# Second-layer pipeline of the two-layer GNN kernel: which cross-engine waits guard the reuse of the PL banks and of Gh, lrt, vv, avh and lr

A Trainium2 kernel in raw Bass, reviewed for correctness before it was run.

## The reference

~~~python
import numpy as np
import jax
import jax.numpy as jnp
def _softmax(x, axis=-1):
    return jax.nn.softmax(x, axis=axis)
def _gelu(x):
    return jax.nn.gelu(x, approximate=True)
def _silu(x):
    return jax.nn.silu(x)
def _sigmoid(x):
    return jax.nn.sigmoid(x)
def _layernorm(x, axis=-1, eps=1e-05):
    m = jnp.mean(x, axis=axis, keepdims=True)
    v = jnp.var(x, axis=axis, keepdims=True)
    return (x - m) / jnp.sqrt(v + eps)
def _scatter_add(tgt, idx, src, axis=0):
    return tgt.at[idx].add(src)
def _segment_sum(src, seg, n):
    return jax.ops.segment_sum(src, seg, n)
kernel_name = 'mk_adj_preln_d2_adj_r2_a92edd'
def setup_inputs(seed: int=0):
    np.random.seed(seed)
    _w = jnp.asarray
    def _rec_inputs():
        import jax
        import jax.numpy as jnp
        _gk = jax.random.key(seed)
        x = 7.22e-05 + 1 * jax.random.normal(jax.random.fold_in(_gk, 1), (16, 512, 128), jnp.float32)
        _a = jax.random.bernoulli(jax.random.fold_in(_gk, 2), 0.0078125, (512, 512))
        _a = jnp.logical_or(_a, jnp.swapaxes(_a, -1, -2))
        _a = jnp.logical_or(_a, jnp.eye(512, dtype=bool))
        _af = _a.astype(jnp.float32)
        _af = _af * jax.random.uniform(jax.random.fold_in(_gk, 3), (512, 512), jnp.float32, 0.05, 0.000976562)
        adj = _af
        return (x, adj)
    x, adj = _rec_inputs()
    def _L0_gnn_setup():
        import jax, jax.numpy as jnp
        import numpy as np
        N_STEPS = 8
        SPATIAL_SCALE = 1.0
        key = jax.random.key(seed)
        ks = jax.random.split(key, 6)
        B, N, D = (32, 512, 128)
        x = jax.random.normal(ks[0], (B, N, D), dtype=jnp.float32)
        adj_mx = jax.random.uniform(ks[1], (N, N), dtype=jnp.float32) / N
        alpha_train = jnp.ones((N,), dtype=jnp.float32)
        w = jnp.eye(D, dtype=jnp.float32) + 0.01 * jax.random.normal(ks[2], (D, D), dtype=jnp.float32)
        d = jax.random.uniform(ks[3], (D,), dtype=jnp.float32)
        fc_in_w = jax.random.normal(ks[4], (D, D), dtype=jnp.float32) * (1.0 / np.sqrt(D))
        fc_in_b = jnp.zeros((D,), dtype=jnp.float32)
        return {'x': x, 'adj_mx': adj_mx, 'alpha_train': alpha_train, 'w': w, 'd': d, 'fc_in_w': fc_in_w, 'fc_in_b': fc_in_b, 'vt': 0}
    _L0_gnn_all = _L0_gnn_setup()
    _L0_gnn_in = {k: v for k, v in _L0_gnn_all.items() if k in ('alpha_train', 'w', 'd', 'fc_in_w', 'fc_in_b')}
    del _L0_gnn_all
    def _L1_gnn_setup():
        import jax, jax.numpy as jnp
        import numpy as np
        BT, N, D, HEADS, E = (512, 64, 128, 4, 256)
        LRELU_SLOPE = 0.2
        EPS = 1e-08
        key = jax.random.key(seed)
        ks = jax.random.split(key, 8)
        d = D
        return {'H': jax.random.normal(ks[0], (BT, N, d), jnp.float32), 'W_lin': jax.random.normal(ks[1], (d, d), jnp.float32) / np.sqrt(d).astype(np.float32), 'W_val': jax.random.normal(ks[2], (d, d), jnp.float32) / np.sqrt(d).astype(np.float32), 'a': jax.random.normal(ks[3], (HEADS, d // HEADS), jnp.float32), 'W_out': jax.random.normal(ks[4], (d, d), jnp.float32) / np.sqrt(d).astype(np.float32), 'A0': jax.random.uniform(ks[5], (N, N), jnp.float32), 'src': jax.random.randint(ks[6], (E,), 0, N, jnp.int32), 'dst': jax.random.randint(ks[7], (E,), 0, N, jnp.int32)}
    _L1_gnn_all = _L1_gnn_setup()
    _L1_gnn_in = {k: v for k, v in _L1_gnn_all.items() if k in ('W_lin', 'W_val', 'a', 'W_out', 'src', 'dst')}
    del _L1_gnn_all
    return {'x': x, 'adj': adj, 'L0_gnn_alpha_train': _L0_gnn_in['alpha_train'], 'L0_gnn_w': _L0_gnn_in['w'], 'L0_gnn_d': _L0_gnn_in['d'], 'L0_gnn_fc_in_w': _L0_gnn_in['fc_in_w'], 'L0_gnn_fc_in_b': _L0_gnn_in['fc_in_b'], 'L1_gnn_W_lin': _L1_gnn_in['W_lin'], 'L1_gnn_W_val': _L1_gnn_in['W_val'], 'L1_gnn_a': _L1_gnn_in['a'], 'L1_gnn_W_out': _L1_gnn_in['W_out'], 'L1_gnn_src': _L1_gnn_in['src'], 'L1_gnn_dst': _L1_gnn_in['dst']}
def reference(x, adj, L0_gnn_alpha_train, L0_gnn_w, L0_gnn_d, L0_gnn_fc_in_w, L0_gnn_fc_in_b, L1_gnn_W_lin, L1_gnn_W_val, L1_gnn_a, L1_gnn_W_out, L1_gnn_src, L1_gnn_dst):
    import jax
    import jax.numpy as jnp
    def _L0_gnn_ref(x, adj_mx, alpha_train, w, d, fc_in_w, fc_in_b, vt):
        import jax, jax.numpy as jnp
        import numpy as np
        N_STEPS = 8
        SPATIAL_SCALE = 1.0
        x0 = jax.lax.stop_gradient(x)
        h = jnp.einsum('bnd,ed->bne', x, fc_in_w) + fc_in_b
        alph = jax.nn.sigmoid(alpha_train)[:, None]
        d_clamped = jnp.clip(d, 0.0, 1.0)
        w_eff = w * d_clamped @ w.T
        dt = jnp.float32(SPATIAL_SCALE / N_STEPS)
        def euler_step(h, _):
            ax = jnp.einsum('nm,bmd->bnd', adj_mx, h)
            f = alph * 0.5 * (ax - h) + h @ w_eff - h + x0
            return (h + dt * f, None)
        h, _ = jax.lax.scan(euler_step, h, None, length=N_STEPS)
        return h
    def _L1_gnn_ref(H, W_lin, W_val, a, W_out, A0, src, dst):
        import jax, jax.numpy as jnp
        import numpy as np
        BT, N, D, HEADS, E = (512, 64, 128, 4, 256)
        LRELU_SLOPE = 0.2
        EPS = 1e-08
        bt, n, d = H.shape
        h, dh = a.shape
        Xq = (H @ W_lin.T).reshape(bt, n, h, dh)
        Xv = (H @ W_val.T).reshape(bt, n, h, dh)
        Qs = Xq[:, src]
        Kt = Xq[:, dst]
        e = jnp.einsum('behd,hd->beh', jax.nn.leaky_relu(Qs + Kt, LRELU_SLOPE), a)
        e = e + jnp.log(A0[src, dst] + EPS)[None, :, None]
        e_t = e.transpose(1, 0, 2)
        m = jax.ops.segment_max(e_t, src, num_segments=n)
        ex = jnp.exp(e_t - m[src])
        denom = jax.ops.segment_sum(ex, src, num_segments=n)
        attn = ex / denom[src]
        Vt = Xv[:, dst].transpose(1, 0, 2, 3)
        Y = jax.ops.segment_sum(attn[..., None] * Vt, src, num_segments=n)
        Y = Y.transpose(1, 0, 2, 3).reshape(bt, n, d)
        return Y @ W_out.T
    h = jnp.maximum(_layernorm(x, axis=-1), 0.0)
    x = x + _L0_gnn_ref(h, adj, L0_gnn_alpha_train, L0_gnn_w, L0_gnn_d, L0_gnn_fc_in_w, L0_gnn_fc_in_b, 0)
    h = jnp.maximum(_layernorm(x, axis=-1), 0.0)
    x = x + _L1_gnn_ref(h, L1_gnn_W_lin, L1_gnn_W_val, L1_gnn_a, L1_gnn_W_out, adj, L1_gnn_src, L1_gnn_dst)
    return x
_drawn_inputs = setup_inputs
def setup_inputs(seed=0):
    import zlib
    import numpy as np
    out = dict(_drawn_inputs(seed))
    spreads = {'L0_gnn_alpha_train': (1.0, 0.2), 'L0_gnn_fc_in_b': (0.0, 0.1)}
    factors = {}
    for name, (base, spread) in spreads.items():
        noise = np.random.default_rng([zlib.crc32(name.encode()), seed]).standard_normal(out[name].shape)
        drawn = base * np.exp(spread * noise) if base else spread * noise
        out[name] = jnp.asarray(drawn.astype(out[name].dtype))
    for name, factor in factors.items():
        out[name] = (out[name] * factor).astype(out[name].dtype)
    return out
~~~

## The kernel before

This version passed the check below.

Parts that the change does not touch are left out, as marked.

~~~python
from contextlib import ExitStack
from math import comb
import concourse.bass as bass
from concourse import mybir
ALU = mybir.AluOpType
ACT = mybir.ActivationFunctionType
AX_X = mybir.AxisListType.X
F32 = mybir.dt.float32
F32R = mybir.dt.float32r
I32 = mybir.dt.int32
U32 = mybir.dt.uint32
P = 128
STEPS = 8
DT = 1.0 / STEPS
POW = 3
LN_EPS = 1e-5
LOG_EPS = 1e-8
SLOPE = 0.2
FAR = -1e30
LEAST = -3e38
def gnn_two_layers(nc, x, adj, alpha, w, d, fc_w, fc_b, W_lin, W_val, a, W_out, src, dst, out):
    B, N, D = x.shape
    E = src.shape[0]
    HEADS, DH = a.shape
    NT = N // P
    ET = E // P
    GB = 4
    NG = B // GB
    W = GB * D
    GH = GB * HEADS
    BLOCKS = (STEPS + POW) // POW
    assert D == P and N == NT * P and E == 2 * P and NT == 4 and BLOCKS == 3 and W == 512
    with ExitStack() as ctx:
        def sb(name, shape, dt=F32, where=ctx):
            return where.enter_context(nc.sbuf_tensor(name, shape, dt))
        def sem(name):
            return ctx.enter_context(nc.semaphore(name))
        X = sb("X", [P, NG, GB, NT, D])
        MT = [sb(f"MT{j}_{k}", [P, NT, N], F32R) for j in (1, 2, 3) for k in ("hi", "lo")]
# ... lines 40 to 42 left out
        TB = sb("TB", [P, NT, D])
# ... lines 44 to 73 left out
        with ExitStack() as early:
            A = sb("A", [P, NT, N], F32, early)
# ... lines 76 to 118 left out
        def ztk(k):
            return zt[:, k * D:(k + 1) * D] if k < STEPS else feat[:, 3, :]
        def ccols(i):
            return small[:, 22 + POW * i:22 + POW * (i + 1)]
        bank = [ctx.enter_context(nc.psum_tensor(f"bank{i}", [P, 512], F32)) for i in range(8)]
        PV, PZ, PA, PL = bank[0:2], bank[2:4], bank[4:6], bank[6:8]
        names = """ld_adj ld_alpha ld_w ld_stack ld_cols ld_idx ld_l1 iota_done
# ... lines 126 to 129 left out
            x0_t x0_hi x0_lo v_mm v_hi v_lo z_mm z_hi z_lo a1_mm a1_sum c_hi c_lo a2_mm a2_out
            ln2_step ln2_var ln2_std h_t h_hi h_lo g_mm g_hi g_lo u_mm u_t u_lr q_mm q_cp e_mm
            soft_step e_shift e_exp attn_ready bc_mm av_f av_hi av_lo y_mm y_hi y_lo s_mm s_out stored
            """.split()
        S = type("Semaphores", (), {n: sem(n) for n in names})
# ... lines 135 to 137 left out
        def xg(g, b=None, t=None):
            v = X[:, bass.ds(g, 1), :, :, :]
            if t is None:
                return v[:, :, b, :, :].rearrange("p o t d -> p (o t) d")
            if b is None:
                return v[:, :, :, t, :].rearrange("p o b d -> p (o b) d")
            return v[:, :, b, t, :].rearrange("p o d -> p (o d)")
        def ht(t):
            return (lrt if t % 2 else xt)[:, :]
        def part(t):
            return slice(t * P, (t + 1) * P)
        block = ctx.enter_context(nc.Block())
        @block.sync
        def _(sp):
# ... lines 152 to 165 left out
            with sp.Fori(0, NG) as g:
                sp.wait_ge(S.s_out, g * NT + NT)
                sp.dma_start(out_d[bass.ds(g, 1)].rearrange("o p b t d -> (o p) b t d"),
                             X[:, bass.ds(g, 1), :, :, :].rearrange("p o b t d -> p (o b) t d")).then_inc(S.stored, 16)
# ... lines 170 to 188 left out
        def _(pe):
# ... lines 190 to 199 left out
            def setup_power(i):
                if i == 1:
                    pe.wait_ge(S.ld_stack, 32)
                    pe.wait_ge(S.r_sb, 3)
                else:
                    pe.wait_ge(S.st_sb, i - 1)
                pe.matmul(PZ[1][:, 0:2 * D + 1], R, stack[:, i - 1, :], start=True, stop=True).then_inc(S.st_mm, 1)
# ... lines 207 to 233 left out
            def setup_bias():
# ... lines 235 to 238 left out
                for j, parts in enumerate(([onesr[:, :]], [M1h, M1l], [M2h, M2l])):
                    for m in parts:
                        for t in range(NT if j else 1):
                            rhs = m[:, t, :] if j else onesr[:, :]
                            mm = pe.matmul(PL[0][:, :], rowsel[:, j, :], rhs, start=(n == 0), stop=(n == 4 * NT))
                            n += 1
# ... lines 245 to 264 left out
                for s in range(2):
                    for t in range(ET):
                        mm = pe.matmul(PL[0][:, s * E:(s + 1) * E], ecolb[:, s, t, :], perm[:, t, :], start=(t == 0), stop=(t == ET - 1))
                for r in range(ET):
                    for t in range(ET):
                        mm = pe.matmul(PL[1][:, 2 * r:2 * r + 2], perm[:, t, part(r)], colf[:, t, :], start=(t == 0), stop=(t == ET - 1))
                mm.then_inc(S.ed_mm, 1)
            def setup_logs():
                pe.wait_ge(S.ed_log, 2)
                for t in range(ET):
                    mm = pe.matmul(PL[0][0:GH, part(t)], logb[:, t, :], ident[:, :], start=True, stop=True)
                mm.then_inc(S.lg_mm, 1)
            def powers(g, b):
                n = g * GB + b
                pe.wait_ge(S.x0_lo, n + 1)
                xs = b % 2
                for j in range(POW):
                    i = g * (GB * POW) + (b * POW + j)
                    o = PV[(b * POW + j) % 2]
                    first = type(g) is int and g == 0 and b == 0
                    if not (first and j < 2):
                        pe.wait_ge(S.v_lo, i - 1)
                    if first and j < 2:
                        pe.wait_ge(S.mt_lo, 3 * NT)
                    for t in range(NT):
                        if j == 0:
                            pe.matmul(o[:, part(t)], x0h[:, xs, t, :], identr[:, :], start=True, stop=False)
                            mm = pe.matmul(o[:, part(t)], x0l[:, xs, t, :], identr[:, :], start=False, stop=True)
                        else:
                            mh, ml = (M1h, M1l) if j == 1 else (M2h, M2l)
                            mm = product(o[:, :], x0h[:, xs, t, :], x0l[:, xs, t, :], mh[:, t, :], ml[:, t, :],
                                         t == 0, t == NT - 1)
                    mm.then_inc(S.v_mm, 1)
            def blocks(g, b):
                for t in range(NT):
                    i = g * (GB * NT) + (b * NT + t)
                    if t == 0:
                        pe.wait_ge(S.v_lo, g * (GB * POW) + (b * POW + POW))
                    if type(g) is int and g == 0 and b == 0 and t < 2:
                        pe.wait_ge(S.zk_lo, STEPS + 1)
                    else:
                        pe.wait_ge(S.z_lo, i - 1)
                    o = PZ[t % 2][:, 0:BLOCKS * D]
                    for j in range(POW):
                        mm = product(o, Vh[:, b % 2, j, part(t)], Vl[:, b % 2, j, part(t)], Zh[:, j, :], Zl[:, j, :],
                                     j == 0, j == POW - 1)
                    mm.then_inc(S.z_mm, 1)
            def cube(g, t, stage):
                if stage == 1:
                    if t == 0:
                        pe.wait_ge(S.z_lo, g * (GB * NT) + GB * NT)
                        if not (type(g) is int and g == 0):
                            pe.wait_ge(S.av_f, g * 2)
                    if t >= 2:
                        pe.wait_ge(S.a1_sum, g * NT + (t - 1))
                    bh, bl = B2h, B2l
                else:
                    if t == 0:
                        pe.wait_ge(S.c_lo, g * NT + NT)
                    if t >= 2:
                        pe.wait_ge(S.a2_out, g * NT + (t - 1))
                    bh, bl = Ch, Cl
                for m in range(NT):
                    mm = product(PA[t % 2][:, :], M3h[:, m, part(t)], M3l[:, m, part(t)], bh[:, m, :], bl[:, m, :],
                                 m == 0, m == NT - 1)
                mm.then_inc(S.a1_mm if stage == 1 else S.a2_mm, 1)
            def gather(g, b):
                if b == 0:
                    pe.wait_ge(S.h_lo, g * NT + NT)
                if b < 2:
                    pe.wait_ge(S.s_out, g * NT)
                elif b == 2:
                    pe.wait_ge(S.u_lr, g * 2 + 1)
                else:
                    pe.wait_ge(S.q_cp, g * 2 + 1)
                o = PL[b % 2][:, :]
                for t in range(NT):
                    pe.matmul(o, Ch[:, t, part(b)], gat[:, t, :], start=(t == 0), stop=False)
                    mm = pe.matmul(o, Cl[:, t, part(b)], gat[:, t, :], start=False, stop=(t == NT - 1))
                mm.then_inc(S.g_mm, 1)
            def project(g, p):
                pe.wait_ge(S.g_lo, g * GB + (2 * p + 2))
                product(PL[0][:, :], linh[:, :], linl[:, :], Gh[:, :, 0:E], Gl[:, :, 0:E], True, True).then_inc(S.u_mm, 1)
                product(PL[1][:, :], valh[:, :], vall[:, :], Gh[:, :, E:2 * E], Gl[:, :, E:2 * E], True, True).then_inc(S.q_mm, 1)
            def scores(g, p):
                pe.wait_ge(S.u_lr, g * 2 + (p + 1))
                if p == 0:
                    pe.wait_ge(S.a2_out, g * NT + NT)
                for b in range(2 * p, 2 * p + 2):
                    mm = pe.matmul(PA[0][0:GH, 0:E], apad[:, b, :], lr[:, (b % 2) * E:(b % 2 + 1) * E],
                                   start=(b == 0), stop=(b == GB - 1))
                mm.then_inc(S.e_mm, 1)
            def spread(g, p):
                if p == 0:
                    pe.wait_ge(S.attn_ready, g + 1)
                for b in range(2 * p, 2 * p + 2):
                    mm = pe.matmul(PA[1 - p][:, (b % 2) * E:(b % 2 + 1) * E], sel[:, b, :], sm[1][:, :], start=True, stop=True)
                mm.then_inc(S.bc_mm, 1)
            def project_out(g, p):
                pe.wait_ge(S.av_lo, g * 2 + (p + 1))
                if p == 0:
                    pe.wait_ge(S.u_lr, g * 2 + 2)
                    pe.wait_ge(S.q_cp, g * 2 + 2)
                for t in range(ET):
                    for b in range(2 * p, 2 * p + 2):
                        mm = product(PL[t][:, part(b)], avh[:, b % 2, part(t)], avl[:, b % 2, part(t)],
                                     outh[:, :], outl[:, :], True, True)
                mm.then_inc(S.y_mm, 1)
            def scatter(g, t):
                if t == 0:
                    pe.wait_ge(S.y_lo, g * ET + ET)
                if t >= 2:
                    pe.wait_ge(S.s_out, g * NT + (t - 1))
                for r in range(ET):
                    pe.matmul(PL[t % 2][:, :], scat[:, r, part(t)], Gh[:, r, :], start=(r == 0), stop=False)
                    mm = pe.matmul(PL[t % 2][:, :], scat[:, r, part(t)], Gl[:, r, :], start=False, stop=(r == ET - 1))
                mm.then_inc(S.s_mm, 1)
            def first_body():
                powers(0, 0)
                powers(0, 1)
                setup_z()
                blocks(0, 0)
                powers(0, 2)
                setup_bias()
                blocks(0, 1)
                powers(0, 3)
                setup_edges()
                blocks(0, 2)
                blocks(0, 3)
                setup_logs()
                pe.wait_ge(S.ed_done, 2)
                for stage in (1, 2):
                    for t in range(NT):
                        cube(0, t, stage)
            def body(g):
                l = g - 1
                powers(g, 0)
                powers(g, 1)
                gather(l, 0)
                gather(l, 1)
                blocks(g, 0)
                project(l, 0)
                powers(g, 2)
# ... lines 408 to 430 left out
                    cube(g, t, 2)
            setup_features()
            setup_power(1)
            setup_transposes()
            for i in range(2, STEPS + 1):
                setup_power(i)
            setup_square(2, M1h, M1l)
            setup_weights()
            setup_square(3, M2h, M2l)
            first_body()
            with pe.Fori(1, NG - 1) as g:
                body(g)
            body(NG - 1)
            l = NG - 1
            for p in range(2):
                gather(l, 2 * p)
                gather(l, 2 * p + 1)
                project(l, p)
                scores(l, p)
            for p in range(2):
                spread(l, p)
                project_out(l, p)
            for t in range(NT):
                scatter(l, t)
        @block.scalar
        def _(act):
            def copy(o, i):
                return act.activation(o, i, ACT.Copy)
            def x0_round(g, b):
                n = g * GB + b
                act.wait_ge(S.x0_t, n + 1)
                if not (type(g) is int and g == 0 and b < 2):
                    act.wait_ge(S.v_mm, n * POW - POW)
                act.activation(x0h[:, b % 2, :, :].rearrange("p t d -> p (t d)"), xt[:, :], ACT.Relu).then_inc(S.x0_hi, 1)
            def powers(g, b):
                n = g * GB + b
                for j in range(POW):
                    act.wait_ge(S.v_mm, g * (GB * POW) + (b * POW + j + 1))
                    if j == 0 and not (type(g) is int and g == 0 and b < 2):
                        act.wait_ge(S.z_mm, n * NT - NT)
                    copy(Vh[:, b % 2, j, :], PV[(b * POW + j) % 2][:, :]).then_inc(S.v_hi, 1)
            def blocks(g, b):
                for t in range(NT):
                    act.wait_ge(S.z_mm, g * (GB * NT) + (b * NT + t + 1))
                    if b == 0 and t == 0:
                        if type(g) is int and g == 0:
                            act.wait_ge(S.mt_mm, 3 * NT)
                            act.wait_ge(S.tb_step, 2)
                            act.wait_ge(S.zt_done, 1)
                        else:
                            act.wait_ge(S.c_lo, g * NT)
                            act.wait_ge(S.a1_mm, g * NT)
                    copy(B1[:, t, part(b)], PZ[t % 2][:, D:2 * D])
                    copy(B2h[:, t, part(b)], PZ[t % 2][:, 2 * D:3 * D]).then_inc(S.z_hi, 1)
            def middle(g, t):
                act.wait_ge(S.a1_sum, g * NT + (t + 1))
                if t == 0 and not (type(g) is int and g == 0):
                    act.wait_ge(S.g_mm, g * GB)
                copy(Ch[:, t, :], B1[:, t, :]).then_inc(S.c_hi, 1)
            def second_norm(g):
                act.wait_ge(S.ln2_var, g + 1)
                act.activation(lnw[:, 4, :], lnw[:, 3, :], ACT.Sqrt).then_inc(S.ln2_std, 1)
                for t in range(NT):
                    act.wait_ge(S.h_t, g * NT + (t + 1))
                    if t == 0:
                        act.wait_ge(S.a2_mm, g * NT + NT)
                    act.activation(Ch[:, t, :], ht(t), ACT.Relu).then_inc(S.h_hi, 1)
            def gather(g, b):
                act.wait_ge(S.g_mm, g * GB + (b + 1))
                if b == 0 and not (type(g) is int and g == 0):
                    act.wait_ge(S.s_mm, g * NT)
                if b == 2:
                    act.wait_ge(S.q_mm, g * 2 + 1)
                copy(Gh[:, b % 2, :], PL[b % 2][:, :]).then_inc(S.g_hi, 1)
            def project(g, p):
                act.wait_ge(S.u_mm, g * 2 + (p + 1))
                if not (type(g) is int and g == 0 and p == 0):
                    act.wait_ge(S.u_lr, g * 2 + p)
                act.activation(lrt[:, :], PL[0][:, :], ACT.Copy, scale=SLOPE).then_inc(S.u_t, 1)
                act.wait_ge(S.q_mm, g * 2 + (p + 1))
                if p == 0 and not (type(g) is int and g == 0):
                    act.wait_ge(S.av_lo, g * 2)
                copy(vv[:, 2 * p:2 * p + 2, :].rearrange("p b e -> p (b e)"), PL[1][:, :]).then_inc(S.q_cp, 1)
            def exponent(g):
                act.wait_ge(S.e_shift, g + 1)
                act.activation(sm[2][:, :], sm[1][:, :], ACT.Exp).then_inc(S.e_exp, 1)
            def weigh(g, p):
                act.wait_ge(S.av_f, g * 2 + (p + 1))
                if not (type(g) is int and g == 0 and p == 0):
                    act.wait_ge(S.y_mm, g * 2 + p)
                copy(avh[:, :, :].rearrange("p b e -> p (b e)"),
                     vv[:, 2 * p:2 * p + 2, :].rearrange("p b e -> p (b e)")).then_inc(S.av_hi, 1)
            def edge_out(g, t):
                if t == 0:
                    act.wait_ge(S.y_mm, g * 2 + 2)
                copy(Gh[:, t, :], PL[t][:, :]).then_inc(S.y_hi, 1)
            def setup():
                act.wait_ge(S.ld_alpha, 16)
                act.activation(small[:, 16:16 + NT], small[:, 0:NT], ACT.Sigmoid).then_inc(S.sig_done, 1)
                act.wait_ge(S.m_done, NT)
                copy(Mh[:, :, :, :].rearrange("p t c q -> p (t c q)"), Mf[:, :, :, :].rearrange("p t c q -> p (t c q)")).then_inc(S.m_hi, 1)
                for c in range(NT):
                    act.wait_ge(S.mt_mm, c + 1)
                    copy(M1h[:, c, :], (PV + PA)[c][:, :]).then_inc(S.mt_hi, 1)
                act.wait_ge(S.ln1_var, 1)
                act.activation(lnw[:, 4, :], lnw[:, 3, :], ACT.Sqrt).then_inc(S.ln1_std, 1)
                for j, m in ((1, M2h), (2, M3h)):
                    for c in range(NT):
                        act.wait_ge(S.mt_mm, NT * j + c + 1)
                        copy(m[:, c, :], (PV + PA)[c][:, :]).then_inc(S.mt_hi, 1)
                    if j == 1:
                        act.wait_ge(S.w_mm3, 1)
                        for i, m3 in enumerate((linh, valh, outh)):
                            copy(m3[:, :], PL[0][:, part(i)]).then_inc(S.w_hi, 1)
                        for g in range(1, NG):
                            act.wait_ge(S.ln1_var, g + 1)
                            act.activation(lnw[:, 4, :], lnw[:, 3, :], ACT.Sqrt).then_inc(S.ln1_std, 1)
                        x0_round(0, 0)
                        x0_round(0, 1)
            def setup_z():
                for k in range(STEPS + 1):
                    act.wait_ge(S.zt_mm, k + 1)
                    copy(Zh[:, k % POW, part(k // POW)], PZ[k % 2][:, 0:P]).then_inc(S.zk_hi, 1)
            def setup_bias():
                act.wait_ge(S.tb_mm, 1)
                copy(urow, PL[0][0:POW, :]).then_inc(S.u_sb, 1)
                act.wait_ge(S.tb_mm, 2)
                copy(crow[:, :], PL[1][0:POW, 0:BLOCKS * D]).then_inc(S.u_sb, 1)
                for t in range(NT):
                    act.wait_ge(S.tb_mm, 3 + t)
                    copy(bb[:, t, :], PL[t % 2][:, 0:BLOCKS * D]).then_inc(S.bb_sb, 1)
                act.wait_ge(S.bb_sb, NT)
                copy(tbh[:, :, :], bb[:, :, 2 * D:3 * D]).then_inc(S.tb_hi, 1)
                act.wait_ge(S.tb_step, 4)
                copy(tbh[:, :, :], TB[:, :, :]).then_inc(S.tb_hi, 1)
            def setup_logs():
                act.wait_ge(S.ed_log, 1)
                act.activation(picked[:, :], picked[:, :], ACT.Ln).then_inc(S.ed_pick, 1)
            def first_body():
                powers(0, 0)
                x0_round(0, 2)
                powers(0, 1)
                x0_round(0, 3)
                setup_z()
                blocks(0, 0)
                powers(0, 2)
                x0_round(1, 0)
                setup_bias()
                blocks(0, 1)
                powers(0, 3)
                x0_round(1, 1)
                blocks(0, 2)
                blocks(0, 3)
                setup_logs()
                for t in range(NT):
                    middle(0, t)
                second_norm(0)
            def body(g, last):
                l = g - 1
# ... lines 590 to 597 left out
                powers(g, 2)
                if not last:
                    x0_round(g + 1, 0)
                gather(l, 2)
# ... lines 602 to 604 left out
                powers(g, 3)
                if not last:
                    x0_round(g + 1, 1)
                exponent(l)
# ... lines 609 to 635 left out
        def _(dve):
            def tt(o, x_, y_, op):
                return dve.tensor_tensor(o, x_, y_, op)
            def ts(o, x_, s1, s2, op0, op1=None):
                return dve.tensor_scalar(o, x_, s1, s2, op0, op1) if op1 is not None else dve.tensor_scalar(o, x_, s1, s2, op0)
            def stt(o, x_, s, y_, op0, op1):
                return dve.scalar_tensor_tensor(out=o, in0=x_, scalar=s, in1=y_, op0=op0, op1=op1)
# ... lines 643 to 668 left out
            NORM_STEPS = 8
# ... lines 670 to 676 left out
                n = GB * NT
                norm_small(g, g * NORM_STEPS, S.ln1_step, S.ln1_var, S.ln1_std,
                           mean1[:, g * n:(g + 1) * n], rstd1[:, g * n:(g + 1) * n])
            def x0_norm(g, b):
                n = g * GB + b
                if not (type(g) is int and n == 0):
                    dve.wait_ge(S.x0_lo, n)
                if b == 2 and not (type(g) is int and g == 0):
                    dve.wait_ge(S.h_lo, g * NT)
                for t in range(NT):
                    n = g * (GB * NT) + (b * NT + t)
                    mm = ts(xt[:, part(t)], xg(g, b, t), mean1[:, bass.ds(n, 1)], rstd1[:, bass.ds(n, 1)],
                            ALU.subtract, ALU.mult)
                mm.then_inc(S.x0_t, 1)
            def x0_low(g, b):
                dve.wait_ge(S.x0_hi, g * GB + (b + 1))
                stt(x0l[:, b % 2, :, :].rearrange("p t d -> p (t d)"), xt[:, :], 0.0,
                    x0h[:, b % 2, :, :].rearrange("p t d -> p (t d)").bitcast(F32), ALU.max, ALU.subtract).then_inc(S.x0_lo, 1)
            def powers(g, b):
                for j in range(POW):
                    dve.wait_ge(S.v_hi, g * (GB * POW) + (b * POW + j + 1))
                    low(Vl[:, b % 2, j, :], PV[(b * POW + j) % 2][:, :], Vh[:, b % 2, j, :]).then_inc(S.v_lo, 1)
            def blocks(g, b):
                for t in range(NT):
                    dve.wait_ge(S.z_hi, g * (GB * NT) + (b * NT + t + 1))
                    tt(xg(g, b, t), PZ[t % 2][:, 0:D], xg(g, b, t), ALU.add)
                    low(B2l[:, t, part(b)], PZ[t % 2][:, 2 * D:3 * D], B2h[:, t, part(b)]).then_inc(S.z_lo, 1)
            def middle_sum(g, t):
                dve.wait_ge(S.a1_mm, g * NT + (t + 1))
                tt(B1[:, t, :], PA[t % 2][:, :], B1[:, t, :], ALU.add).then_inc(S.a1_sum, 1)
            def middle_low(g, t):
                dve.wait_ge(S.c_hi, g * NT + (t + 1))
                low(Cl[:, t, :], B1[:, t, :], Ch[:, t, :]).then_inc(S.c_lo, 1)
            def first_layer(g, t):
                dve.wait_ge(S.a2_mm, g * NT + (t + 1))
                tt(xg(g, None, t), PA[t % 2][:, :].rearrange("p (b d) -> p b d", b=GB), xg(g, None, t), ALU.add).then_inc(S.a2_out, 1)
                dve.wait_ge(S.a2_out, g * NT + (t + 1))
                tt(xg(g, None, t), xg(g, None, t), TB[:, t:t + 1, :].to_broadcast([P, GB, D]), ALU.add).then_inc(S.tb_added, 1)
                dve.wait_ge(S.tb_added, g * NT + (t + 1))
                dve.memset(small[:, 31:32], 0.0)
                for b in range(GB):
                    mm = dve.bn_stats(stats[:, b * NT + t, :], xg(g, b, t))
                mm.then_inc(S.ln2_step, 1)
            def second_norm(g, x0_made):
                L2 = NT + NORM_STEPS
                dve.wait_ge(S.ln2_step, g * L2 + NT)
                norm_small(g, g * L2 + NT, S.ln2_step, S.ln2_var, S.ln2_std, small[:, 32:48], small[:, 48:64])
                for t in range(NT + 1):
                    if t < NT:
                        if t == 0:
                            dve.wait_ge(S.x0_lo, x0_made)
                        elif t == 1 and not (type(g) is int and g == 0):
                            dve.wait_ge(S.u_lr, g * 2)
                        elif t >= 2:
                            dve.wait_ge(S.h_lo, g * NT + (t - 1))
                        for b in range(GB):
                            n = b * NT + t
                            mm = ts(ht(t)[:, part(b)], xg(g, b, t), small[:, 32 + n:33 + n], small[:, 48 + n:49 + n],
                                    ALU.subtract, ALU.mult)
                        mm.then_inc(S.h_t, 1)
                    if t:
                        dve.wait_ge(S.h_hi, g * NT + t)
                        stt(Cl[:, t - 1, :], ht(t - 1), 0.0, Ch[:, t - 1, :].bitcast(F32),
                            ALU.max, ALU.subtract).then_inc(S.h_lo, 1)
            def gather(g, b):
                dve.wait_ge(S.g_hi, g * GB + (b + 1))
                low(Gl[:, b % 2, :], PL[b % 2][:, :], Gh[:, b % 2, :]).then_inc(S.g_lo, 1)
            def leaky(g, p):
                dve.wait_ge(S.u_t, g * 2 + (p + 1))
                if not (type(g) is int and g == 0 and p == 0):
                    dve.wait_ge(S.e_mm, g * 2 + p)
                tt(lr[:, :], PL[0][:, :], lrt[:, :], ALU.max).then_inc(S.u_lr, 1)
            SOFT = 6
            def scan(o, mask, v, first, op0, op1):
                return dve.tensor_tensor_scan(o, mask, v, first, op0, op1)
            def softmax(g):
                dve.wait_ge(S.e_mm, g * 2 + 2)
                tt(sm[0][:, :], PA[0][0:GH, 0:E], lgrow[:, :], ALU.add).then_inc(S.soft_step, 1)
                dve.wait_ge(S.soft_step, g * SOFT + 1)
                scan(sm[1][:, :], far[:, 0:E], sm[0][:, :], LEAST, ALU.add, ALU.max).then_inc(S.soft_step, 1)
                dve.wait_ge(S.soft_step, g * SOFT + 2)
                scan(sm[2][:, ::-1], far[:, 1:E + 1][:, ::-1], sm[1][:, ::-1], LEAST, ALU.add, ALU.max).then_inc(S.soft_step, 1)
                dve.wait_ge(S.soft_step, g * SOFT + 3)
                tt(sm[1][:, :], sm[0][:, :], sm[2][:, :], ALU.subtract).then_inc(S.e_shift, 1)
            def softmax_end(g):
                dve.wait_ge(S.e_exp, g + 1)
                scan(sm[0][:, :], same[:, 0:E], sm[2][:, :], 0.0, ALU.mult, ALU.add).then_inc(S.soft_step, 1)
                dve.wait_ge(S.soft_step, g * SOFT + 4)
                scan(sm[1][:, ::-1], same[:, 1:E + 1][:, ::-1], sm[0][:, ::-1], 0.0, ALU.mult, ALU.max).then_inc(S.soft_step, 1)
                dve.wait_ge(S.soft_step, g * SOFT + 5)
                dve.reciprocal(sm[0][:, :], sm[1][:, :]).then_inc(S.soft_step, 1)
                dve.wait_ge(S.soft_step, g * SOFT + 6)
                tt(sm[1][:, :], sm[2][:, :], sm[0][:, :], ALU.mult).then_inc(S.attn_ready, 1)
            def weigh(g, p):
                dve.wait_ge(S.bc_mm, g * 2 + (p + 1))
                v = vv[:, 2 * p:2 * p + 2, :].rearrange("p b e -> p (b e)")
                tt(v, PA[1 - p][:, :], v, ALU.mult).then_inc(S.av_f, 1)
            def weigh_low(g, p):
                dve.wait_ge(S.av_hi, g * 2 + (p + 1))
                low(avl[:, :, :].rearrange("p b e -> p (b e)"), vv[:, 2 * p:2 * p + 2, :].rearrange("p b e -> p (b e)"),
                    avh[:, :, :].rearrange("p b e -> p (b e)")).then_inc(S.av_lo, 1)
            def edge_out(g, t):
                dve.wait_ge(S.y_hi, g * ET + (t + 1))
                low(Gl[:, t, :], PL[t][:, :], Gh[:, t, :]).then_inc(S.y_lo, 1)
            def second_layer(g, t):
                dve.wait_ge(S.s_mm, g * NT + (t + 1))
                tt(xg(g, None, t), PL[t % 2][:, :].rearrange("p (b d) -> p b d", b=GB), xg(g, None, t), ALU.add).then_inc(S.s_out, 1)
            def setup():
                dve.wait_ge(S.iota_done, 8)
                ts(ident[:, :], idgrid, 0.0, None, ALU.is_equal).then_inc(S.id_done, 1)
                ts(stack[:, 0, D:2 * D], idgrid, 0.0, None, ALU.is_equal).then_inc(S.r_sb, 1)
                ts(identr[:, :], idgrid, 0.0, None, ALU.is_equal)
                dve.wait_ge(S.sig_done, 1)
                ts(scol_col[:, :], small[:, 16:16 + NT], DT / 2, None, ALU.mult)
                ts(ccol[:, :], small[:, 16:16 + NT], -DT / 2, 1.0 - DT, ALU.mult, ALU.add).then_inc(S.m_step, 1)
                dve.wait_ge(S.ld_cols, 32)
                ts(small[:, 20:21], small[:, 4:5], 0.0, 1.0, ALU.max, ALU.min).then_inc(S.z_step, 1)
                dve.wait_ge(S.r_mm, 1)
                dve.wait_ge(S.z_step, 1)
                ts(wTd, PZ[0][:, 0:P], small[:, 20:21], DT, ALU.mult, ALU.mult)
                dve.tensor_copy(wT, PZ[0][:, 0:P]).then_inc(S.r_sb, 1)
                dve.wait_ge(S.m_step, 1)
                dve.wait_ge(S.ld_adj, 16)
                for t in range(NT):
                    m = Mf[:, t, :, :].rearrange("p c q -> p (c q)")
                    ts(m, nodegrid, nodecol[:, t:t + 1], ccol[:, t:t + 1], ALU.is_equal, ALU.mult).then_inc(S.m_step, 1)
                for t in range(NT):
                    dve.wait_ge(S.m_step, 2 + t)
                    stt(Mf[:, t, :, :], A[:, t, :].rearrange("p (q c) -> p c q", c=NT), scol_col[:, t:t + 1],
                        Mf[:, t, :, :], ALU.mult, ALU.add).then_inc(S.m_done, 1)
                dve.wait_ge(S.r_mm, 2)
                dve.tensor_copy(R, PZ[0][:, P:2 * P]).then_inc(S.r_sb, 1)
                dve.wait_ge(S.st_mm, 1)
                dve.tensor_copy(stack[:, 1, :], PZ[1][:, 0:2 * D + 1]).then_inc(S.st_sb, 1)
                for c in range(NT):
                    dve.wait_ge(S.mt_hi, c + 1)
                    low(M1l[:, c, :], (PV + PA)[c][:, :], M1h[:, c, :]).then_inc(S.mt_lo, 1)
                dve.wait_ge(S.m_hi, 1)
                low(Ml[:, :, :, :].rearrange("p t c q -> p (t c q)"), Mf[:, :, :, :].rearrange("p t c q -> p (t c q)"),
                    Mh[:, :, :, :].rearrange("p t c q -> p (t c q)")).then_inc(S.m_lo, 1)
# ... lines 817 to 836 left out
            def setup_zt():
# ... lines 838 to 844 left out
                for i in range(STEPS):
                    dve.wait_ge(S.z_step, n)
                    for k in range(STEPS - i):
                        last = stt(ztk(k), stack[:, i, D:2 * D], DT * comb(i + k, k), ztk(k), ALU.mult, ALU.add)
                    last.then_inc(S.z_step if i < STEPS - 1 else S.zt_done, 1)
                    n += 1
                for k in range(STEPS + 1):
# ... lines 852 to 858 left out
            def setup_ones():
# ... lines 860 to 864 left out
                for j in range(POW):
                    if j == 0:
                        dve.wait_ge(S.tb_step, 2)
                    mm = dve.memset(rowsel[:, j, j:j + 1].bitcast(F32), 1.0 if j else 1.0 / P)
                mm.then_inc(S.tb_step, 1)
            def setup_bias():
# ... lines 871 to 964 left out
            def body(g, last):
# ... lines 966 to 976 left out
                powers(g, 2)
                if not last:
                    x0_norm(g + 1, 0)
                    x0_low(g + 1, 0)
# ... lines 981 to 984 left out
                powers(g, 3)
                if not last:
                    x0_norm(g + 1, 1)
                    x0_low(g + 1, 1)
# ... lines 989 to 1011 left out
                for t in range(1, NT):
                    first_layer(g, t)
                second_norm(g, NG * GB if last else g * GB + (GB + 2))
            setup()
            setup_zt()
# ... lines 1017 to 1035 left out
def kernel(x, adj, L0_gnn_alpha_train, L0_gnn_w, L0_gnn_d, L0_gnn_fc_in_w, L0_gnn_fc_in_b,
# ... lines 1037 to 1045 left out
    for name, value in given.items():
        v = np.ascontiguousarray(value)
        arrays[f"in_{name}"] = v
        args.append(nc.dram_tensor(f"in_{name}", v.shape, mybir.dt.from_np(v.dtype), kind="ExternalInput").ap())
    out = nc.dram_tensor("out", arrays["in_x"].shape, F32, kind="ExternalOutput").ap()
# ... lines 1051 to 1053 left out
~~~

## The change

The second layer takes many cross-engine waits to protect buffers that are reused from one trip or one half to the next. Several of those orderings already follow from another wait in the same chain together with each engine's program order. The change drops such waits on the tensor, scalar and vector queues and keeps those that carry an ordering of their own, so each trip spends fewer sequencer instructions. Arithmetic, buffers and increments stay the same.

~~~diff
--- before.py
+++ after.py
@@ -330,13 +330,11 @@
                 mm.then_inc(S.a1_mm if stage == 1 else S.a2_mm, 1)
             def gather(g, b):
                 if b == 0:
                     pe.wait_ge(S.h_lo, g * NT + NT)
-                if b < 2:
-                    pe.wait_ge(S.s_out, g * NT)
-                elif b == 2:
+                if b == 2:
                     pe.wait_ge(S.u_lr, g * 2 + 1)
-                else:
+                elif b == 3:
                     pe.wait_ge(S.q_cp, g * 2 + 1)
                 o = PL[b % 2][:, :]
                 for t in range(NT):
                     pe.matmul(o, Ch[:, t, part(b)], gat[:, t, :], start=(t == 0), stop=False)
@@ -496,29 +494,23 @@
                         act.wait_ge(S.a2_mm, g * NT + NT)
                     act.activation(Ch[:, t, :], ht(t), ACT.Relu).then_inc(S.h_hi, 1)
             def gather(g, b):
                 act.wait_ge(S.g_mm, g * GB + (b + 1))
-                if b == 0 and not (type(g) is int and g == 0):
-                    act.wait_ge(S.s_mm, g * NT)
                 if b == 2:
                     act.wait_ge(S.q_mm, g * 2 + 1)
                 copy(Gh[:, b % 2, :], PL[b % 2][:, :]).then_inc(S.g_hi, 1)
             def project(g, p):
                 act.wait_ge(S.u_mm, g * 2 + (p + 1))
-                if not (type(g) is int and g == 0 and p == 0):
-                    act.wait_ge(S.u_lr, g * 2 + p)
                 act.activation(lrt[:, :], PL[0][:, :], ACT.Copy, scale=SLOPE).then_inc(S.u_t, 1)
                 act.wait_ge(S.q_mm, g * 2 + (p + 1))
-                if p == 0 and not (type(g) is int and g == 0):
-                    act.wait_ge(S.av_lo, g * 2)
                 copy(vv[:, 2 * p:2 * p + 2, :].rearrange("p b e -> p (b e)"), PL[1][:, :]).then_inc(S.q_cp, 1)
             def exponent(g):
                 act.wait_ge(S.e_shift, g + 1)
                 act.activation(sm[2][:, :], sm[1][:, :], ACT.Exp).then_inc(S.e_exp, 1)
             def weigh(g, p):
                 act.wait_ge(S.av_f, g * 2 + (p + 1))
-                if not (type(g) is int and g == 0 and p == 0):
-                    act.wait_ge(S.y_mm, g * 2 + p)
+                if p == 1:
+                    act.wait_ge(S.y_mm, g * 2 + 1)
                 copy(avh[:, :, :].rearrange("p b e -> p (b e)"),
                      vv[:, 2 * p:2 * p + 2, :].rearrange("p b e -> p (b e)")).then_inc(S.av_hi, 1)
             def edge_out(g, t):
                 if t == 0:
@@ -742,10 +734,8 @@
                 dve.wait_ge(S.g_hi, g * GB + (b + 1))
                 low(Gl[:, b % 2, :], PL[b % 2][:, :], Gh[:, b % 2, :]).then_inc(S.g_lo, 1)
             def leaky(g, p):
                 dve.wait_ge(S.u_t, g * 2 + (p + 1))
-                if not (type(g) is int and g == 0 and p == 0):
-                    dve.wait_ge(S.e_mm, g * 2 + p)
                 tt(lr[:, :], PL[0][:, :], lrt[:, :], ALU.max).then_inc(S.u_lr, 1)
             SOFT = 6
             def scan(o, mask, v, first, op0, op1):
                 return dve.tensor_tensor_scan(o, mask, v, first, op0, op1)
~~~

## The check

The check is the build for the chip, then a run in the instruction-level simulator with its race detector on. The run must end, and the outputs must be finite and agree with the reference within bounds. The ways it can end:

A. it passes
B. a data race: two accesses to the same memory (SBUF, PSUM or DRAM) that nothing orders, a PSUM bank conflict among them
C. a semaphore race: a wait that different increments can meet, or an increment or clear that is not ordered with a wait and can change what the wait sees
D. deadlock or hang: instructions wait on each other for ever, whether the build finds the cycle, the simulator stops, or the run times out
E. NaN or inf turns up in an output or on the way
F. wrong values: finite, but they differ from the reference by more than the check allows
G. a read of memory that was never written or still holds another tile's data, or an access out of bounds
H. the build refuses the kernel: no space, an operand or instruction that the hardware rules do not allow, or a check of the builder such as low-precision accumulation
I. the chip stops the program with an error

## The review, before the run

Only waits are removed. No increment, address, shape or operand moves, so a new deadlock, a build refusal or a numeric change on ordered data is not expected. The question is whether each lost ordering survives by another path.

The unchanged code already depends on two rules. One increment on the last instruction of a group covers the earlier ones on that engine, as in `mm.then_inc(S.x0_t, 1)` after four `ts`. Order also passes through a third engine: PE reuses PV on `v_lo` alone although ACT reads PV too. The Trainium skill's TensorE page also says that matmuls complete in program order.

**PL[0] and PL[1] in PE `gather`, lost `s_out >= g*NT`.** The last readers are DVE `second_layer(g-1, 2)` and `(g-1, 3)`. `gather(g,0)` still waits for `h_lo >= g*NT + NT`, raised by `second_norm(g)`. That is the last call of DVE `body(g)`, so `second_layer(g-1, ...)` precedes it. `gather(g,1)` follows on the same queue. At g = 0 the old wait was for 0 and gave nothing. The waits for b = 2 and b = 3 are unchanged. Safe, including against a PSUM bank collision.

**Gh in ACT `gather`, lost `s_mm >= g*NT`.** The PE reader is `scatter(g-1, ...)`. ACT waits for `g_mm >= g*GB + (b+1)`, raised by a later PE matmul. DVE's `edge_out` read finishes before `y_lo`, which `scatter` awaits. Safe.

**lrt in ACT `project`, lost `u_lr >= g*2 + p`.**
- For p = 1, `u_mm` comes from `project(g,1)`. That needs `g_lo` of `gather(g,3)`, issued after `gather(g,2)` waited for `u_lr >= g*2 + 1`.
- For p = 0, `project_out(g-1,0)` waited for `u_lr >= (g-1)*2 + 2 = g*2` earlier on PE.
- lrt also serves as `ht(1)` and `ht(3)`. Those reads end before `h_lo = g*NT + NT`, which `gather(g,0)` awaits. Safe.

**vv in ACT `project`, lost `av_lo >= g*2`.** `project_out(g-1,1)` waits for `av_lo >= (g-1)*2 + 2 = g*2` before PE reaches `project(g,0)`, and ACT waits for that `q_mm`. Safe.

**avh in ACT `weigh`, lost for p = 0.** `av_f` follows `bc_mm`, which follows `spread(g,0)`, which follows `project_out(g-1,1)` on PE. ACT's `edge_out(g-1,0)` also waited for `y_mm >= g*2`. For p = 1 the wait is kept with the same value, `g*2 + 1`. avl follows through `av_hi`. Safe.

**lr in DVE `leaky`, lost `e_mm >= g*2 + p`: least trust.** PE `scores` reads lr. The remaining chain is `u_t`, then `u_mm`, then PE `project(g,p)`. For p = 0, `scores(g-1,1)` precedes `project(g,0)`, since softmax and scatter lie between. For p = 1, PE must issue `scores(g,0)` before `project(g,1)`. The tail does so: `project(l, p)` then `scores(l, p)` for each p.

In `body` the place of `scores(l,0)` is left out. ACT must run `project(l,1)` before `powers(g,3)`, because `exponent(l)` follows closely. The four missing DVE lines before `powers(g,3)` fit `gather`, `gather`, `blocks` and `leaky(l,1)`. In the old code that `leaky` waited for `scores(l,0)`, while PE's `powers(g,3)` at j = 2 needs a later `v_lo` from DVE. So `scores(l,0)` had to come before that point, or the old kernel would have hung. The only bad slot left is directly after `project(l,1)`. The natural slot is beside `gather(l,2)`, which waits for the same `u_lr >= l*2 + 1`. If the bad slot were used, the failure would be a write-after-read race on lr.

**Semaphores.** Each affected semaphore has one incrementing engine, and the remaining thresholds are unchanged. `s_mm`, `s_out`, `av_lo` and `e_mm` still have other waiters.

Chances: A 87%, B 9%, C 1%, D 1%, E 0.3%, F 1%, G 0.3%, H 0.3%, I 0.1%.

Forecast: A

## The result

The version passed the check.

## An earlier try

An earlier version of this change deadlocked:

~~~text
DeadlockException: Deadlock detected!
simulate(): machine quiescent with 39 timeline(s) still parked — deadlock:
  core 0 I-2335: parked on SemWait { wait: SyncWait { sync_type: semaphore, id: 171, ant_name: Some("g_mm"), wait_mode: sem_ge_reg, wait_value: None, wait_reg: Some("Activation_tmp_2332") }, receive_overhead_ns: 8 }
  core 0 I-2337: parked on DeviceAcquire { device: Engine { engine: Activation, component: WAIT_STAGE }, role: OTHER, parts: DeviceParts { mask: 65535, mode: 0 } }
  core 0 I-3474: parked on SemWait { wait: SyncWait { sync_type: semaphore, id: 172, ant_name: Some("g_hi"), wait_mode: sem_ge_reg, wait_value: None, wait_reg: Some("DVE_tmp_3471") }, receive_overhead_ns: 7 }
  core 0 I-3476: parked on DeviceAcquire { device: Engine { engine: DVE, component: WAIT_STAGE }, role: OTHER, parts: DeviceParts { mask: 65535, mode: 0 } }
  core 0 I-4256: parked on SemWait { wait: SyncWait { sync_type: semaphore, id: 96, ant_name: Some("barrier_Pool_Activation_PE_DVE_SP_gather"), wait_mode: sem_ge_imm, wait_value: Some(4), wait_reg: None }, receive_overhead_ns: 8 }
[cut]
~~~

From that version to this one:

~~~diff
--- before.py
+++ after.py
@@ -327,19 +327,19 @@
                 for m in range(NT):
                     mm = product(PA[t % 2][:, :], M3h[:, m, part(t)], M3l[:, m, part(t)], bh[:, m, :], bl[:, m, :],
                                  m == 0, m == NT - 1)
                 mm.then_inc(S.a1_mm if stage == 1 else S.a2_mm, 1)
             def gather(g, b):
                 if b == 0:
                     pe.wait_ge(S.h_lo, g * NT + NT)
                 if b == 2:
                     pe.wait_ge(S.u_lr, g * 2 + 1)
-                else:
+                elif b == 3:
                     pe.wait_ge(S.q_cp, g * 2 + 1)
                 o = PL[b % 2][:, :]
                 for t in range(NT):
                     pe.matmul(o, Ch[:, t, part(b)], gat[:, t, :], start=(t == 0), stop=False)
                     mm = pe.matmul(o, Cl[:, t, part(b)], gat[:, t, :], start=False, stop=(t == NT - 1))
                 mm.then_inc(S.g_mm, 1)
             def project(g, p):
                 pe.wait_ge(S.g_lo, g * GB + (2 * p + 2))
                 product(PL[0][:, :], linh[:, :], linl[:, :], Gh[:, :, 0:E], Gl[:, :, 0:E], True, True).then_inc(S.u_mm, 1)
~~~

## Which parts matter

Each of these was run through the same check:

- the change without its part at lines 334 to 338 (from `if b < 2:`) of the kernel before: passed the check
- the change without its part at lines 507 to 512 (from `if not (type(g) is int and g == 0 and p == 0):`) of the kernel before: passed the check
- the change without its part at lines 519 to 520 (from `if not (type(g) is int and g == 0 and p == 0):`) of the kernel before: passed the check

## Why

Each removed wait is implied by a wait that stays, together with program order on the engines' queues. Where a call of `body` stands in lines left out, its place is inferred from the printed tail and the passing run. The full change passed with the race detector on.

**PL[0] and PL[1].** `second_layer(g-1, t)` reads them on DVE. PE's `gather(g,0)` keeps `pe.wait_ge(S.h_lo, g * NT + NT)`. That value is reached by `second_norm(g)`, the last call of DVE's `body(g)`, after the `second_layer(g-1, t)` calls. So `s_out >= g*NT` already holds there, and `gather(g,1)` comes next on the same queue.

**Gh.** ACT's copy waits for `g_mm >= g*GB + (b+1)`. The PE matmul that raises it comes after `scatter(g-1, t)`, the old reader.

**lrt and vv.** For p = 0, `project_out(g-1,0)` waited for `u_lr >= (g-1)*2 + 2 = g*2`, and `project_out(g-1,1)` for `av_lo >= g*2`. Both precede `project(g,0)` on PE, and ACT waits for that call's `u_mm` and `q_mm`. For p = 1, `gather(g,2)` waited for `u_lr >= g*2 + 1` before `project(g,1)` was issued.

**avh.** For p = 0, ACT's own `edge_out(g-1,0)` already waited for `y_mm >= (g-1)*2 + 2 = g*2`. For p = 1 the wait is kept with its old value, `g*2 + 1`.

**lr.** For p = 0, DVE's `softmax(g-1)` waits for `e_mm >= (g-1)*2 + 2 = g*2`, the removed threshold. For p = 1, the chain through `u_mm` holds if `scores(g,0)` comes before `project(g,1)` on PE. The printed tail has that order. The lines of `body` that place `scores(l,0)` are left out, so for the loop the order rests on the passing run.

**The slip that does break it.** The earlier try had `else:` where this version has `elif b == 3:`. The test `if b == 0` stands alone, so b = 0 and b = 1 both fell into the `else` and waited for `q_cp >= g*2 + 1`.

In PE's `body(g)` the order is `gather(l,0)`, `gather(l,1)`, `blocks(g,0)`, `project(l,0)`. On the first trip l = 0 and the threshold is 1. The printed code raises `q_cp` only in ACT's `project`, after `q_mm >= 1`. That `q_mm` comes from PE's `project(0,0)`, which stands behind the waiting `gather(0,0)`. PE therefore waits for its own later instruction.

The report fits: ACT is parked on `g_mm` and DVE on `g_hi`, both downstream of `gather`. No entry naming PE's own wait is among the lines shown; the report is cut. The single-line difference between the two versions decides the cause.

**The opposite slip.** Dropping the b = 3 wait as well would leave `gather(l,3)` in the tail free to overwrite PL[1] while ACT copies it into `vv`. `scores(l,0)` waits for `u_lr`, which follows `u_t` but not `q_cp`. Not run.

**What the runs do not settle.** Three runs each put one part back: PE `gather`, ACT `project`, ACT `weigh`. All passed. They show that the rest of the change passes without each one of these three edits, which is expected since restoring a redundant wait does no harm. ACT `gather` and DVE `leaky` were not varied alone. No run removes a wait that this version keeps, so the runs leave open whether the kept `y_mm` wait at p = 1 is needed.

## On a chip

No chip run is shown. The removed orderings now lean on in-order queues, including PE finishing matmuls in issue order, which the Trainium skill's TensorE page supports. If one did not hold for PL[0] or PL[1], the skill's PSUM page says that two engines meeting on one bank and quadrant at the same time raise an error and damage data rather than stall.

## The review in hindsight

The forecast was right. What decided it was tracing the removed orderings to kept waits, some on the same semaphore with the same number, such as `u_lr >= (g-1)*2 + 2 = g*2` in `project_out(g-1,0)`, and some on another semaphore, such as `h_lo` for the PL banks, and noting that the b = 2 and b = 3 waits in `gather` are unchanged.

The treatment of `lr` for p = 0 took a longer path than needed. It argued from PE order that `scores(g-1,1)` precedes `project(g,0)`. A direct line was printed: `dve.wait_ge(S.e_mm, g * 2 + 2)` in `softmax`, on the DVE queue that runs `leaky`, which for g-1 is exactly the removed `g*2`. For p = 1 the review named the one slot it could not exclude and gave it the race chance, which is fair with those `body` lines left out.

## What to carry to other kernels

Before deleting a wait, find the kept wait that already implies it, on the same semaphore or on one raised later in the chain, and work out both thresholds in numbers for each half and trip. Then read the remaining branches again: collapsing `if / elif / else` can send cases that lost their own wait into the last branch. A wait whose increment depends on a later instruction of the waiting engine's own queue hangs when it is reached; in the earlier try that was the first trip. A run that passes with a wait put back does not show whether that wait is needed.
